# A change to a kernel

A Trainium2 kernel in raw Bass. Each change is traced through the code before it is run; then its result is given, and at the end why.

## The inputs

The reference program's inputs, by name, type and shape:

~~~text
x: float32 [16, 256, 256]
ctx_1024: float32 [16, 256, 256]
mask_BxSxS2_fk0: float32 [16, 256, 256]
L0_xattn_Wq: float32 [256, 256]
L0_xattn_bq: float32 [256]
L0_xattn_Wk: float32 [256, 256]
L0_xattn_bk: float32 [256]
L0_xattn_Wv: float32 [256, 256]
L0_xattn_bv: float32 [256]
L0_xattn_Wo: float32 [256, 256]
L0_xattn_bo: float32 [256]
L0_xattn_Wg: float32 [256, 256]
L0_xattn_bg: float32 [256]
L0_xattn_W1: float32 [1024, 256]
L0_xattn_b1: float32 [1024]
L0_xattn_W2: float32 [256, 1024]
L0_xattn_b2: float32 [256]
L0_xattn_g1: float32 [256]
L0_xattn_be1: float32 [256]
L0_xattn_g2: float32 [256]
L0_xattn_be2: float32 [256]
L1_xattn_ln1_s: float32 [256]
L1_xattn_ln1_b: float32 [256]
L1_xattn_sa_wq: float32 [256, 256]
L1_xattn_sa_wk: float32 [256, 256]
L1_xattn_sa_wv: float32 [256, 256]
L1_xattn_sa_wo: float32 [256, 256]
L1_xattn_ln2_s: float32 [256]
L1_xattn_ln2_b: float32 [256]
L1_xattn_ca_wq: float32 [256, 256]
L1_xattn_ca_wk: float32 [256, 256]
L1_xattn_ca_wv: float32 [256, 256]
L1_xattn_ca_wo: float32 [256, 256]
L1_xattn_ln3_s: float32 [256]
L1_xattn_ln3_b: float32 [256]
L1_xattn_mlp_w1: float32 [256, 1024]
L1_xattn_mlp_b1: float32 [1024]
L1_xattn_mlp_w2: float32 [1024, 256]
L1_xattn_mlp_b2: float32 [256]
~~~

## The kernel

This version passes the check below. Parts that the changes do not touch are left out, as marked.

~~~python
from contextlib import ExitStack
import concourse.bass as bass
from concourse import mybir
F32 = mybir.dt.float32
F32R = mybir.dt.float32r
BF16 = mybir.dt.bfloat16
ALU = mybir.AluOpType
ACT = mybir.ActivationFunctionType
AX_X = mybir.AxisListType.X
P = 128
B, S, D = 16, 256, 256
H, HD = 16, 16
FF = 1024
KC = D // P
TT = S // P
FT = FF // P
CH = 4
BLK = 32
NPASS = 3
MLP = (0, 2)
KEYED = (1, 2)
ALL = (0, 1, 2)
NTASK = NPASS * B
Q_PARTS = (0, 0, 1, 1, 0, 2)
K_PARTS = (0, 1, 0, 1, 2, 0)
NBLK = len(Q_PARTS)
ROWS = NBLK * HD
NSPLIT = 3
TOP = CH * NSPLIT
VW = HD + 1
HEAD = tuple(8 * (c // 2) + 2 * j + c % 2 for c in range(CH) for j in range(CH))
LN_EPS = (1e-5, 1e-6, 1e-6)
MASKED = 1e9
HUGE = 3e38
WQ, WK, WV, WO, WG = range(5)
C_LN, C_LN2, C_BQ, C_BK, C_B1, NCOL = 0, 12, 20, 22, 24, 40
R_BV, R_BO, R_BG, R_B2, NROW = 0, 1, 2, 3, 5
UNITS = (("a", 0, (WQ, WK, WV)), ("a", 0, (WO, WG)), ("w1", 0, ()), ("w2", 0, ()),
         ("a", 1, (WQ, WK, WV)), ("a", 1, (WO,)), ("w1", 1, ()), ("w2", 1, ()),
         ("a", 2, (WQ, WK, WV)), ("a", 2, (WO,)))
LAG = 3
T_LAG, E_LAG = 6, 7
PV_LAG = (8, 11, 11)
V_AT = 10
UNIT_AT = {(-2, 14): (0,), (-1, 13): (1,), (0, 3): (2,), (0, 12): (3,),
           (14, 12): (4,), (16, 13): (5,), (17, 9): (6,), (17, 14): (7,), (30, 12): (8,), (32, 13): (9,)}
UNIT_LOAD_AT = {(-2, 2): 0, (-1, 0): 1, (-1, 14): 2, (0, 5): 3, (1, 0): 4, (15, 0): 5, (17, 1): 6, (17, 11): 7,
                (18 - 1, 15): 8, (31, 0): 9}
UNIT_QKV, UNIT_O = {0: 0, 1: 4, 2: 8}, {0: 1, 1: 5, 2: 9}
GATE_AT, W2_AT = 12, (11, 12, 14)
O_AT = (13, 14, 13)
UNIT_W1, UNIT_W2 = {0: 2, 2: 6}, {0: 3, 2: 7}
class Task:
    def __init__(self, p, c, i=None):
        self.p, self.c, self.i, self.par = p, c, i, c % 2
        self.b = c if i is None else i * 2 + c
        self.first = i is None and c == 0
class Step:
    def __init__(self, s=None, p=0, j=0, i=None):
        self.s = s
        def at(off):
            if i is not None:
                return Task(p, 2 + j + off, i)
            return Task((s + off) // B, (s + off) % B) if 0 <= s + off < NTASK else None
        self.nxt2, self.nxt, self.cur = at(2), at(1), at(0)
        self.prev, self.old, self.older = at(-1), at(-2), at(-3)
def steps(eng, body):
    for s in range(-2, 2):
        body(Step(s))
    for p in range(NPASS):
        with eng.Fori(0, (B - 4) // 2) as i:
            for j in range(2):
                body(Step(p=p, j=j, i=i))
        for s in range(B * p + B - 2, B * p + B + 2):
            body(Step(s))
class Event:
    def __init__(self, sem, per=1, passes=ALL, credit=0):
        self.sem, self.per, self.passes, self.credit = sem, per, passes, credit
    def after(self, task, k=None):
        before = B * sum(q < task.p for q in self.passes)
        if task.p not in self.passes:
            return before * self.per + self.credit
        k = self.per if k is None else k
        const = (before + task.c) * self.per + k + self.credit
        return const if task.i is None else task.i * (2 * self.per) + const
class DmaEvent:
    def __init__(self, sems, dmas=1, passes=ALL, credit=0):
        self.sems, self.dmas, self.passes, self.credit = sems, dmas, passes, credit
    def of(self, task):
        return self.sems[task.par]
    def after(self, task):
        before = B * sum(q < task.p for q in self.passes)
        const = 16 * (self.dmas * ((before + task.c) // 2 + 1) + self.credit)
        return const if task.i is None else task.i * (16 * self.dmas) + const
def two_layers(nc, x, ctx, mask, wa, wm1, wm2, cols, rows, ident, out):
    with ExitStack() as es:
        def sb(name, shape, dt=F32):
            return es.enter_context(nc.sbuf_tensor(name, shape, dt))
        def sem(name):
            return es.enter_context(nc.semaphore(name))
        def ev(name, per=1, passes=ALL, credit=0):
            return Event(sem(name), per, passes, credit)
        def dev(name, dmas=1, passes=ALL, credit=0):
            return DmaEvent([sem(f"{name}_{i}") for i in range(2)], dmas, passes, credit)
# ... lines 105 to 109 left out
        cols_sb = sb("cols_sb", [P, NCOL])
# ... lines 111 to 116 left out
        tf_a, tf_b = sb("tf_a", [P, KC, S]), sb("tf_b", [P, KC, S])
        xt_hi, xt_lo = sb("xt_hi", [P, KC, S], F32R), sb("xt_lo", [P, KC, S], F32R)
        c_in = sb("c_in", [P, TT, D])
        ct_hl = sb("ct_hl", [P, 2, KC, S], F32R)
        ct_hi, ct_lo = ct_hl[:, 0], ct_hl[:, 1]
        q_f, k_f = sb("q_f", [P, KC, S]), sb("k_f", [P, KC, S])
        q_part, k_part = sb("q_part", [P, 3, KC, S], BF16), sb("k_part", [P, 3, KC, S], BF16)
# ... lines 124 to 127 left out
        top = sb("top", [P, 2, TT, CH])
        top_part = sb("top_part", [P, 2, TT, CH, NSPLIT], BF16)
        top_rest = sb("top_rest", [P, TT, CH])
        zeros = sb("zeros", [P, TT, CH])
# ... lines 132 to 143 left out
        x2t_hi, x2t_lo = sb("x2t_hi", [P, KC, S], F32R), sb("x2t_lo", [P, KC, S], F32R)
# ... lines 145 to 149 left out
        s_ps = es.enter_context(nc.psum_tensor("s_ps", [P, 2, 512], F32))
        t_ps = es.enter_context(nc.psum_tensor("t_ps", [P, 2, 512], F32))
        o_ps = es.enter_context(nc.psum_tensor("o_ps", [P, 512], F32))
        m_ps = es.enter_context(nc.psum_tensor("m_ps", [P, 512], F32))
        d_ps = es.enter_context(nc.psum_tensor("d_ps", [P, 2, 512], F32))
        x_mid = nc.dram_tensor("x_mid", (2, B, S, D), F32, kind="Internal").ap()
        ct_kept = nc.dram_tensor("ct_kept", (B, P, 2, KC, S), F32, kind="Internal").ap()
        parts = nc.dram_tensor("parts", (2, 2, 3, KC, HD, H // KC, S), BF16, kind="Internal").ap()
        def tokens(dram):
            return dram.rearrange("(t p) d -> p t d", p=P)
        passed = sem("passed")
# ... lines 161 to 163 left out
        ct_stored, ct_landed = dev("ct_stored", 1, (0,)), dev("ct_landed", 1, (2,))
        q_written, k_written = dev("q_written", KC), dev("k_written", KC)
        stacked, stored = dev("stacked", 2 * NBLK), dev("stored", credit=1)
        xt_mm, ct_mm, x2t_mm = ev("xt_mm"), ev("ct_mm", 1, (0,)), ev("x2t_mm", 1, MLP)
        q_mm, k_mm, v_mm = ev("q_mm"), ev("k_mm"), ev("v_mm")
        s_mm, t_mm, pv_mm = ev("s_mm", H), ev("t_mm", H, (0,)), ev("pv_mm", CH)
        top_mm, st_mm = ev("top_mm", CH, KEYED), ev("st_mm", H, KEYED)
        proj_mm = ev("proj_mm")
        w1_mm, w2_mm = ev("w1_mm", 4, MLP), ev("w2_mm", 1, MLP)
        xt_f, ct_f, x2t_f = ev("xt_f"), ev("ct_f", 1, (0,)), ev("x2t_f", 1, MLP)
        q_done, k_done = ev("q_done"), ev("k_done")
# ... lines 175 to 177 left out
        setup, chosen, zeroed = sem("setup"), sem("chosen"), sem("zeroed")
        causal_made, unit_hi, unit_lo = sem("causal_made"), sem("unit_hi"), sem("unit_lo")
        ln_stats, ln_mv, ln_ve, x_hat = ev("ln_stats"), ev("ln_mv"), ev("ln_ve"), ev("x_hat")
        ln2_stats, ln2_mv = ev("ln2_stats", 1, MLP), ev("ln2_mv", 1, MLP)
        ln2_ve, x2_hat_done = ev("ln2_ve", 1, MLP), ev("x2_hat_done", 1, MLP)
        xt_h, ct_h, x2t_h, ot_h = ev("xt_h"), ev("ct_h", 1, (0,)), ev("x2t_h", 1, MLP), ev("ot_h")
        q_p1, q_p2, k_p1, k_p2 = ev("q_p1"), ev("q_p2"), ev("k_p1"), ev("k_p2")
        v_done, u_done, pt_odd = ev("v_done"), ev("u_done", H), ev("pt_odd", H // 2, (0,))
        top_1, top_r, top_2, top_3 = (ev(f"top_{n}", CH, KEYED) for n in ("1", "r", "2", "3"))
        bias_done, rden_done, o_norm = ev("bias_done", 1, (0,)), ev("rden_done"), ev("o_norm")
# ... lines 188 to 193 left out
        def has(task, passes=ALL):
            return task is not None and task.p in passes
        def earlier_head(st, h, back):
            return (st.cur, h - back) if h >= back else (st.prev, h - back + H)
        def head_at(st, h, lag, passes):
            t, ht = earlier_head(st, h, lag)
            return (t, ht) if has(t, passes) else (None, 0)
        def chunk_at(st, h, back=0):
            for t, n in ((st.cur, h), (st.prev, h + H)):
                n -= (PV_LAG[t.p] if t else 0) + back
                if t and n % CH == 0 and 0 <= n < H:
                    return t, n // CH
            return None, 0
        def ring_free(eng, st, t, ht):
            back = (t, ht - 8) if ht >= 8 else (st.prev if t is st.cur else st.old, ht + 8)
            if back[0] and ht % CH < 2:
                eng.wait_ge(pv_mm.sem, pv_mm.after(back[0], back[1] // CH + 1))
# ... lines 211 to 239 left out
            def source(task):
                return x[task.b] if task.p == 0 else x_mid[task.p - 1, task.b]
# ... lines 242 to 333 left out
        def _(pe):
# ... lines 335 to 337 left out
            def product(dst, pairs, opens=True, closes=True):
                terms = [t for lh, ll, rh, rl in pairs for t in ((lh, rh), (lh, rl), (ll, rh))]
                for n, (lhs, rhs) in enumerate(terms):
                    last = mm(dst, lhs, rhs, start=(opens and n == 0), stop=(closes and n == len(terms) - 1))
                return last
            def flip(dst, src):
                for k in range(KC):
                    for t in range(TT):
                        last = nc.tensor.transpose(dst[:, k * S + t * P:k * S + (t + 1) * P],
                                                   src[:, t, k * P:(k + 1) * P], ident_sb[:, :])
                return last
            def features(bank, w, src_hi, src_lo):
                for m in range(KC):
                    c = slice(m * P, (m + 1) * P)
                    last = product(d_ps[:, bank, m * S:(m + 1) * S],
                                   [(w_hi[:, w, k, c], w_lo[:, w, k, c], src_hi[:, k, :], src_lo[:, k, :])
                                    for k in range(KC)])
                return last
            def bank_1_free(st):
                if st.nxt:
                    pe.wait_ge(v_done.sem, v_done.after(st.nxt))
                elif has(st.old, MLP):
                    pe.wait_ge(h_done.sem, h_done.after(st.old))
                else:
                    pe.wait_ge(x2_done.sem, x2_done.after(st.old))
            def by_token(bank, sources, opens=True, closes=True):
                for t in range(TT):
                    c = slice(t * P, (t + 1) * P)
                    last = product(d_ps[:, bank, t * D:(t + 1) * D],
                                   [(a_hi[:, k, c], a_lo[:, k, c], w_hi[:, w, k, :], w_lo[:, w, k, :])
                                    for a_hi, a_lo, w in sources for k in range(KC)],
                                   opens and t == 0, closes and t == TT - 1)
                return last
            def weights(task, units):
                if task.first:
                    pe.wait_ge(unit_hi, units[task.p] + 1)
                    pe.wait_ge(unit_lo, units[task.p] + 1)
# ... lines 375 to 386 left out
            def transposed_probs(t, h, st):
                pe.wait_ge(p_done.sem, p_done.after(t, h + 1))
                before, hb = (t, h - 2) if h >= 2 else (st.prev if t is st.cur else st.old, h + H - 2)
                if before and h % 2:
                    pe.wait_ge(pt_odd.sem, pt_odd.after(before, hb // 2 + 1))
                elif before:
                    pe.wait_ge(pt_even.sem, pt_even.after(before, hb // 2 + 1))
                for k in range(TT):
                    for q in range(TT):
                        c = k * S + q * P
                        last = nc.tensor.transpose(t_ps[:, h % 2, c:c + P],
                                                   prob[:, h % 4, q, k * P:(k + 1) * P], ident_sb[:, :])
                last.then_inc(t_mm.sem, 1)
            def top_rows(st, t, c):
                pe.wait_ge(top_3.sem, top_3.after(t, c + 1))
                before = st.prev if t is st.cur else st.old
                if c >= 2:
                    pe.wait_ge(o_done.sem, o_done.after(t, c - 1))
                else:
                    pe.wait_ge(o_done.sem, o_done.after(before, c + 3 if before.p else CH))
                for q in range(TT):
                    last = mm(o_ps[ROWS:ROWS + TOP, S + q * P:S + (q + 1) * P],
                              top_part[:, c % 2, q].rearrange("p j n -> p (j n)"), ident_bf[:, :],
                              start=True, stop=True, tile_position=(0, ROWS))
                last.then_inc(top_mm.sem, 1)
# ... lines 412 to 459 left out
            def slot(st, h):
                if has(st.cur):
                    scores(st, h)
                t, ht = head_at(st, h, LAG, (0,))
                if t:
                    transposed_probs(t, ht, st)
                t, ht = head_at(st, h, CH + 1, KEYED)
                if t and ht % CH == 0:
                    top_rows(st, t, ht // CH)
                if h == 1 and has(st.old, MLP):
# ... lines 470 to 474 left out
                    flip(m_ps, x2_hat).then_inc(x2t_mm.sem, 1)
                if h == 2 and has(st.nxt):
                    weights(st.nxt, UNIT_QKV)
                    pe.wait_ge(xt_h.sem, xt_h.after(st.nxt))
                    pe.wait_ge(xt_l.sem, xt_l.after(st.nxt))
                    if st.old:
                        pe.wait_ge(x2_done.sem, x2_done.after(st.old))
# ... lines 482 to 500 left out
                if 5 <= h <= 8 and has(st.old, MLP):
                    n = h - 5
                    if n == 0:
                        weights(st.old, UNIT_W1)
                        pe.wait_ge(x2t_h.sem, x2t_h.after(st.old))
                        pe.wait_ge(x2t_l.sem, x2t_l.after(st.old))
                        if st.nxt:
                            pe.wait_ge(k_done.sem, k_done.after(st.nxt))
# ... lines 509 to 528 left out
                    by_token(1, [(*kv, WV)]).then_inc(v_mm.sem, 1)
                if h == GATE_AT and has(st.prev, (0,)):
                    weights(st.prev, UNIT_O)
                    pe.wait_ge(ct_h.sem, ct_h.after(st.prev))
                    pe.wait_ge(ct_l.sem, ct_l.after(st.prev))
                    bank_1_free(st)
                    by_token(1, [(ct_hi, ct_lo, WG)], closes=False)
# ... lines 536 to 576 left out
        def _(act):
# ... lines 578 to 585 left out
            def probs(st, h):
                t = st.cur
                act.wait_ge(u_done.sem, u_done.after(t, h + 1))
                for q in range(TT):
                    last = nc.scalar.activation(prob[:, h % 4, q, :], prob[:, h % 4, q, :], ACT.Exp,
                                                bias=neg_max[:, h % 4, q:q + 1], scale=-1.0)
                last.then_inc(p_done.sem, 1)
            def keyed_probs(st, t, h):
                act.wait_ge(st_mm.sem, st_mm.after(t, h + 1))
                ring_free(act, st, t, h)
                n = 384 if t.p == 1 else 512
                nc.scalar.activation(prob_t[:, h % 8, 0:n], t_ps[:, h % 2, 0:n], ACT.Exp, scale=-1.0)\
                    .then_inc(e_done.sem, 1)
            def top_copies(t, c):
                act.wait_ge(top_mm.sem, top_mm.after(t, c + 1))
                first = HEAD[CH * c]
                rows = q_stack[ROWS:ROWS + TOP, t.par, first:first + 2 * CH - 1:2, :]
                nc.scalar.activation(rows, o_ps[ROWS:ROWS + TOP, S:2 * S].unsqueeze(1).to_broadcast([TOP, CH, S]),
                                     ACT.Copy).then_inc(top_row.sem, 1)
            def affine(dst, col_g, col_b, done):
                for k in range(KC):
                    last = nc.scalar.activation(dst[:, k, :], m_ps[:, k * S:(k + 1) * S], ACT.Identity,
                                                bias=cols_sb[:, col_b + k:col_b + k + 1],
                                                scale=cols_sb[:, col_g + k:col_g + k + 1])
                last.then_inc(done.sem, 1)
            def slot(st, h):
                t, ht = head_at(st, h, E_LAG, KEYED)
                if t:
                    keyed_probs(st, t, ht)
                t, ht = head_at(st, h, CH + 1, KEYED)
                if t and ht % CH == 0:
                    top_copies(t, ht // CH)
                if h == 2 and has(st.old, MLP):
                    act.wait_ge(x2t_mm.sem, x2t_mm.after(st.old))
                    if has(st.old, (0,)):
                        act.wait_ge(ct_h.sem, ct_h.after(st.old))
                        act.wait_ge(ct_l.sem, ct_l.after(st.old))
                    else:
                        act.wait_ge(x2t_l.sem, x2t_l.after(st.older if has(st.older, MLP) else Task(0, B - 1)))
                    c = C_LN2 + 4 * MLP.index(st.old.p)
                    affine(tf_b, c, c + 2, x2t_f)
                if h == 3 and has(st.nxt):
                    act.wait_ge(q_mm.sem, q_mm.after(st.nxt))
                    if st.cur:
                        act.wait_ge(q_p3.sem, q_p3.after(st.cur))
                    if st.nxt.p == 0:
                        for m in range(KC):
                            last = nc.scalar.activation(q_f[:, m, :], d_ps[:, 1, m * S:(m + 1) * S], ACT.Identity,
                                                        bias=cols_sb[:, C_BQ + m:C_BQ + m + 1], scale=-0.25)
                    else:
                        last = nc.scalar.activation(q_f[:, :, :], d_ps[:, 1, :].rearrange("p (m s) -> p m s", m=KC),
                                                    ACT.Copy, scale=-0.25)
                    last.then_inc(q_done.sem, 1)
                if h == 4 and has(st.nxt):
                    act.wait_ge(k_mm.sem, k_mm.after(st.nxt))
                    if st.cur:
                        act.wait_ge(k_p3.sem, k_p3.after(st.cur))
                    if st.nxt.p == 0:
                        for m in range(KC):
                            last = nc.scalar.activation(k_f[:, m, :], d_ps[:, 0, m * S:(m + 1) * S], ACT.Identity,
                                                        bias=cols_sb[:, C_BK + m:C_BK + m + 1])
                    else:
                        last = nc.scalar.activation(k_f[:, :, :], d_ps[:, 0, :].rearrange("p (m s) -> p m s", m=KC),
                                                    ACT.Copy)
                    last.then_inc(k_done.sem, 1)
                if h == 5 and has(st.prev, (0,)):
                    act.wait_ge(ct_mm.sem, ct_mm.after(st.prev))
                    if st.old:
                        act.wait_ge(x2t_h.sem, x2t_h.after(st.old))
                        act.wait_ge(x2t_l.sem, x2t_l.after(st.old))
                        act.wait_ge(ct_l.sem, ct_l.after(st.old))
                    nc.scalar.activation(tf_b[:, :, :], m_ps[:, :].rearrange("p (k s) -> p k s", k=KC), ACT.Copy)\
                        .then_inc(ct_f.sem, 1)
                if 6 <= h <= 9 and has(st.old, MLP):
                    n = h - 6
                    act.wait_ge(w1_mm.sem, w1_mm.after(st.old, n + 1))
# ... lines 662 to 669 left out
                if h == 14 and has(st.nxt2):
                    act.wait_ge(xt_mm.sem, xt_mm.after(st.nxt2))
                    if st.nxt:
                        act.wait_ge(xt_l.sem, xt_l.after(st.nxt))
                    c = C_LN + 4 * st.nxt2.p
                    affine(tf_a, c, c + 2, xt_f)
                t, ht = head_at(st, h, LAG, (0,))
                if t and ht % 2 == 0:
                    act.wait_ge(t_mm.sem, t_mm.after(t, ht + 1))
# ... lines 679 to 684 left out
        def _(dve):
# ... lines 686 to 691 left out
            v.tensor_copy(ident_bf[:, :], ident_sb[:, :]).then_inc(setup, 1)
            v.tensor_reduce(one_hot[ROWS:ROWS + TOP, :], ident_sb[ROWS:ROWS + TOP, ROWS:ROWS + TOP]
                            .rearrange("p (j n) -> p j n", n=NSPLIT), AX_X, ALU.add).then_inc(setup, 1)
            v.memset(zeros[:, :, :], 0.0).then_inc(zeroed, 1)
            dve.wait_ge(zeroed, 1)
            def score_guard(st, h):
                t = st.cur
                dve.wait_ge(s_mm.sem, s_mm.after(t, h + 1))
                if t.p == 2:
                    v.tensor_reduce(top[:, h // CH % 2, :, h % CH], s_ps[:, h % 2, :].rearrange("p (q k) -> p q k", q=TT),
                                    AX_X, ALU.min).then_inc(u_done.sem, 1)
                    return
                before, hb = earlier_head(st, h, 4)
                if has(before, (0,)):
                    dve.wait_ge(t_mm.sem, t_mm.after(before, hb + 1))
                if h == 0 and t.p == 0:
                    dve.wait_ge(bias_done.sem, bias_done.after(t))
                if h == 0 and t.first and t.p == 1:
                    dve.wait_ge(causal_made, 3)
                dve.sem_inc(passed, 1)
                for q in range(TT):
                    n = (q + 1) * P if t.p == 1 else S
                    bias = causal[:, q, 0:n] if t.p == 1 else bias_sb[:, t.par, q, 0:n]
                    least = top[:, h // CH % 2, q, h % CH:h % CH + 1] if t.p == 1 else neg_max[:, h % 4, q:q + 1]
                    last = v.tensor_tensor_reduce(prob[:, h % 4, q, 0:n], s_ps[:, h % 2, q * S:q * S + n], bias,
                                                  1.0, HUGE, ALU.add, ALU.min, least)
                last.then_inc(u_done.sem, 1)
            def top_split(st, t, c):
                dve.wait_ge(u_done.sem, u_done.after(t, CH * (c + 1)))
                before, cb = (t, c - 2) if c >= 2 else (st.prev if t is st.cur else st.old, c + 2)
                if has(before, KEYED):
                    dve.wait_ge(top_mm.sem, top_mm.after(before, cb + 1))
                src, part = top[:, c % 2], top_part[:, c % 2]
                v.tensor_tensor(part[:, :, :, 0], src, zeros[:, :, :], ALU.add).then_inc(top_1.sem, 1)
                dve.wait_ge(top_1.sem, top_1.after(t, c + 1))
                v.tensor_tensor(top_rest[:, :, :], src, part[:, :, :, 0], ALU.subtract).then_inc(top_r.sem, 1)
                dve.wait_ge(top_r.sem, top_r.after(t, c + 1))
                v.tensor_tensor(part[:, :, :, 1], top_rest[:, :, :], zeros[:, :, :], ALU.add).then_inc(top_2.sem, 1)
                dve.wait_ge(top_2.sem, top_2.after(t, c + 1))
                v.tensor_tensor(part[:, :, :, 2], top_rest[:, :, :], part[:, :, :, 1], ALU.subtract)\
                    .then_inc(top_3.sem, 1)
            def statistics(src, st_t, done):
                for t in range(TT):
                    last = v.bn_stats(st_t[:, t, :], src[:, t, :])
                last.then_inc(done.sem, 1)
# ... lines 737 to 744 left out
            def normalise(dst, src, mv_t, rstd_t, done):
                for t in range(TT):
                    last = v.tensor_scalar(dst[:, t, :], src[:, t, :], mv_t[:, t, 0:1], rstd_t[:, t:t + 1],
                                           ALU.subtract, ALU.mult)
                last.then_inc(done.sem, 1)
            def slot(st, h):
                t, ht = head_at(st, h, CH, KEYED)
                if t and ht % CH == 0:
                    top_split(st, t, ht // CH)
                if h == 9 and has(st.prev):
                    dve.wait_ge(o_done.sem, o_done.after(st.prev))
                    v.reciprocal(rden[:, :, :], o_q[:, :, :, HD]).then_inc(rden_done.sem, 1)
                    dve.wait_ge(rden_done.sem, rden_done.after(st.prev))
# ... lines 758 to 769 left out
                    if c == 0 and last:
                        dve.wait_ge(o_norm.sem, o_norm.after(last))
                    v.transpose(o_q[:, c].rearrange("p b w -> p (b w)"), o_ps[:, 0:S]).then_inc(o_done.sem, 1)
                if h == 10 and has(st.prev):
                    dve.wait_ge(o_norm.sem, o_norm.after(st.prev))
                    if st.old:
                        dve.wait_ge(ot_l.sem, ot_l.after(st.old))
                    v.transpose(o_f[:, :, :].rearrange("p k s -> p (k s)"),
                                o_n[:, :].rearrange("p k b w -> p (k b w)")).then_inc(ot_f.sem, 1)
                if h == 3 and has(st.old, MLP):
                    dve.wait_ge(x2t_f.sem, x2t_f.after(st.old))
                    v.tensor_copy(x2t_hi[:, :, :], tf_b[:, :, :]).then_inc(x2t_h.sem, 1)
                if h == 3 and has(st.nxt, (0,)):
                    dve.wait_ge(mask_landed.of(st.nxt), mask_landed.after(st.nxt))
                    v.tensor_scalar(bias_sb[:, st.nxt.par], bias_sb[:, st.nxt.par], 1.0, -MASKED,
                                    ALU.subtract, ALU.mult).then_inc(bias_done.sem, 1)
                if h == 4 and has(st.nxt):
                    dve.wait_ge(q_done.sem, q_done.after(st.nxt))
                    if st.cur:
                        dve.wait_ge(q_written.of(st.cur), q_written.after(st.cur))
                    v.tensor_copy(q_part[:, 0], q_f[:, :, :]).then_inc(q_p1.sem, 1)
                if h == 5 and has(st.nxt):
                    dve.wait_ge(k_done.sem, k_done.after(st.nxt))
                    if st.cur:
                        dve.wait_ge(k_written.of(st.cur), k_written.after(st.cur))
                    v.tensor_copy(k_part[:, 0], k_f[:, :, :]).then_inc(k_p1.sem, 1)
                    dve.wait_ge(q_r.sem, q_r.after(st.nxt))
                    v.tensor_copy(q_part[:, 1], q_f[:, :, :]).then_inc(q_p2.sem, 1)
                if h == 6 and has(st.nxt):
                    dve.wait_ge(k_r.sem, k_r.after(st.nxt))
                    v.tensor_copy(k_part[:, 1], k_f[:, :, :]).then_inc(k_p2.sem, 1)
                if h == 6 and has(st.prev, (0,)):
                    dve.wait_ge(ct_f.sem, ct_f.after(st.prev))
                    if st.old:
                        dve.wait_ge(proj_mm.sem, proj_mm.after(st.old))
                        dve.wait_ge(ct_stored.of(st.old), ct_stored.after(st.old))
                    v.tensor_copy(ct_hi[:, :, :], tf_b[:, :, :]).then_inc(ct_h.sem, 1)
                if 7 <= h <= 10 and has(st.old, MLP):
                    n = h - 7
                    dve.wait_ge(h_done.sem, h_done.after(st.old, n + 1))
                    v.tensor_copy(h_hi[:, 2 * n:2 * n + 2, :], h_f[:, n % 2]).then_inc(h_h.sem, 1)
                if h == 10 and has(st.prev):
                    dve.wait_ge(ot_f.sem, ot_f.after(st.prev))
                    if st.old:
                        dve.wait_ge(proj_mm.sem, proj_mm.after(st.old))
# ... lines 815 to 878 left out
                    dve.wait_ge(t_mm.sem, t_mm.after(t, ht + 1))
                    ring_free(dve, st, t, ht)
                    v.tensor_copy(prob_t[:, ht % 8], t_ps[:, 1, :]).then_inc(pt_odd.sem, 1)
                if h == 15 and has(st.nxt2):
                    dve.wait_ge(xt_f.sem, xt_f.after(st.nxt2))
                    if st.nxt:
                        dve.wait_ge(v_mm.sem, v_mm.after(st.nxt))
                    v.tensor_copy(xt_hi[:, :, :], tf_a[:, :, :]).then_inc(xt_h.sem, 1)
                if st.s is not None:
                    for u in UNIT_AT.get((st.s, h), ()):
                        dve.wait_ge(unit_landed, 16 * (u + 1))
# ... lines 890 to 895 left out
        def _(pool):
# ... lines 897 to 903 left out
            pool.wait_ge(causal_made, 4)
            g.affine_select(out=later[:, :], in_=later[:, :], compare_op=ALU.is_ge, fill=MASKED, base=0,
                            pattern=[[1, P]], channel_multiplier=-1).then_inc(causal_made, 1)
            pool.wait_ge(const_landed, 48)
            g.tensor_tensor(rows_sb[:, R_BO, :], rows_sb[:, R_BO, :], rows_sb[:, R_BG, :], ALU.add)\
                .then_inc(causal_made, 1)
            pool.wait_ge(causal_made, 6)
            def sub(dst, a, b, done):
                if b.dtype == F32R:
                    b = b.bitcast(F32)
                g.tensor_tensor(dst, a, b, ALU.subtract).then_inc(done, 1)
            def per_token(row):
                return rows_sb[:, row, :].unsqueeze(1).to_broadcast([P, TT, D])
            def slot(st, h):
                if h == 15 and has(st.nxt2):
                    pool.wait_ge(xt_h.sem, xt_h.after(st.nxt2))
                    sub(xt_lo[:, :, :], tf_a[:, :, :], xt_hi[:, :, :], xt_l.sem)
                if h == 3 and has(st.old, MLP):
                    pool.wait_ge(x2t_h.sem, x2t_h.after(st.old))
                    sub(x2t_lo[:, :, :], tf_b[:, :, :], x2t_hi[:, :, :], x2t_l.sem)
                if h == 4 and has(st.nxt):
                    pool.wait_ge(q_p1.sem, q_p1.after(st.nxt))
                    sub(q_f[:, :, :], q_f[:, :, :], q_part[:, 0], q_r.sem)
                if h == 5 and has(st.nxt):
                    pool.wait_ge(k_p1.sem, k_p1.after(st.nxt))
                    sub(k_f[:, :, :], k_f[:, :, :], k_part[:, 0], k_r.sem)
                    pool.wait_ge(q_p2.sem, q_p2.after(st.nxt))
                    sub(q_part[:, 2], q_f[:, :, :], q_part[:, 1], q_p3.sem)
                if h == 6 and has(st.nxt):
                    pool.wait_ge(k_p2.sem, k_p2.after(st.nxt))
                    sub(k_part[:, 2], k_f[:, :, :], k_part[:, 1], k_p3.sem)
                if h == 6 and has(st.prev, (0,)):
                    pool.wait_ge(ct_h.sem, ct_h.after(st.prev))
                    sub(ct_lo[:, :, :], tf_b[:, :, :], ct_hi[:, :, :], ct_l.sem)
                if 7 <= h <= 10 and has(st.old, MLP):
                    n = h - 7
                    pool.wait_ge(h_h.sem, h_h.after(st.old, n + 1))
                    sub(h_lo[:, 2 * n:2 * n + 2, :], h_f[:, n % 2], h_hi[:, 2 * n:2 * n + 2, :], h_l.sem)
                if h == 10 and has(st.prev, (0,)):
                    pool.wait_ge(res_landed.of(st.prev), res_landed.after(st.prev))
                    g.tensor_tensor(x_res[:, :, :], x_res[:, :, :], per_token(R_BO), ALU.add).then_inc(res_done.sem, 1)
                if h == 10 and has(st.prev):
                    pool.wait_ge(ot_h.sem, ot_h.after(st.prev))
                    sub(ot_lo[:, :, :], o_f[:, :, :], ot_hi[:, :, :], ot_l.sem)
                if h == 12 and has(st.old, MLP):
                    pool.wait_ge(x2_hat_done.sem, x2_hat_done.after(st.old))
                    r = R_B2 + MLP.index(st.old.p)
                    g.tensor_tensor(x2[:, st.old.par], x2[:, st.old.par], per_token(r), ALU.add)\
                        .then_inc(x2b_done.sem, 1)
                if h == 10 and has(st.nxt2):
                    pool.wait_ge(ln_ve.sem, ln_ve.after(st.nxt2))
                    if st.nxt:
                        pool.wait_ge(x_hat.sem, x_hat.after(st.nxt))
                    g.tensor_tensor(rstd[:, :], ve[:, :], minus_half[:, :], ALU.pow).then_inc(ln_rstd.sem, 1)
                if h == 14 and has(st.prev, MLP):
                    pool.wait_ge(ln2_ve.sem, ln2_ve.after(st.prev))
                    g.tensor_tensor(rstd2[:, :], ve2[:, :], minus_half[:, :], ALU.pow).then_inc(ln2_rstd.sem, 1)
                if st.s is not None:
                    for u in UNIT_AT.get((st.s, h), ()):
                        pool.wait_ge(unit_hi, u + 1)
                        _, place, hi, lo = unit_io(u)
                        sub(lo, place, hi, unit_lo)
            steps(pool, lambda st: [slot(st, h) for h in range(H)])
def kernel(**inputs):
# ... lines 968 to 990 left out
    args = [nc.dram_tensor(k, v.shape, mybir.dt.from_np(v.dtype), kind="ExternalInput").ap() for k, v in arrays.items()]
    out = nc.dram_tensor("out", (B, S, D), F32, kind="ExternalOutput").ap()
# ... lines 993 to 996 left out
~~~

## The check

Each version is built for the chip and then run in the instruction-level simulator with its race detector on. The run must end, and the outputs must be finite and agree with the reference within bounds. A version can fail by a data race, a semaphore race, a deadlock, NaN or inf, wrong values, a read of memory that it has not written, or a refusal by the build. The simulator fills memory that was never written with NaN and refuses most reads of bytes that still belong to an earlier tile. The race detector takes semaphore waits and drains, with what follows from them, as order. Queue order serves between TensorE's matmuls and transposes, except in the row-tile case below; on another engine it does not order a compute instruction's write after an earlier compute instruction's read, whatever the distance. It also counts as data races, when nothing orders them, two engines on one PSUM bank and 32-partition quadrant, reads included; two matmuls from different row tiles of one tiling mode into one bank and quadrant; and two Pool instructions in which different Q7 cores both read or both write the same 16 partitions, the cores being counted from each operand's start partition. A wait on an engine's compute instruction covers its earlier compute instructions. Most reads of SBUF or PSUM bytes last written under another tensor's name are refused, padding included.

## Change 1, to the kernel above

~~~diff
--- before.py
+++ after.py
@@ -39,8 +39,8 @@
          ("a", 1, (WQ, WK, WV)), ("a", 1, (WO,)), ("w1", 1, ()), ("w2", 1, ()),
          ("a", 2, (WQ, WK, WV)), ("a", 2, (WO,)))
 LAG = 3
-T_LAG, E_LAG = 6, 7
-PV_LAG = (8, 11, 11)
+R_LAG, T_LAG, E_LAG = 6, 7, 8
+PV_LAG = (8, 12, 12)
 V_AT = 10
 UNIT_AT = {(-2, 14): (0,), (-1, 13): (1,), (0, 3): (2,), (0, 12): (3,),
            (14, 12): (4,), (16, 13): (5,), (17, 9): (6,), (17, 14): (7,), (30, 12): (8,), (32, 13): (9,)}
@@ -180,8 +180,8 @@
         ln_stats, ln_mv, ln_ve, x_hat = ev("ln_stats"), ev("ln_mv"), ev("ln_ve"), ev("x_hat")
         ln2_stats, ln2_mv = ev("ln2_stats", 1, MLP), ev("ln2_mv", 1, MLP)
         ln2_ve, x2_hat_done = ev("ln2_ve", 1, MLP), ev("x2_hat_done", 1, MLP)
-        xt_h, ct_h, x2t_h, ot_h = ev("xt_h"), ev("ct_h", 1, (0,)), ev("x2t_h", 1, MLP), ev("ot_h")
-        q_p1, q_p2, k_p1, k_p2 = ev("q_p1"), ev("q_p2"), ev("k_p1"), ev("k_p2")
+        ot_h = ev("ot_h")
+        q_p2, k_p2 = ev("q_p2"), ev("k_p2")
         v_done, u_done, pt_odd = ev("v_done"), ev("u_done", H), ev("pt_odd", H // 2, (0,))
         top_1, top_r, top_2, top_3 = (ev(f"top_{n}", CH, KEYED) for n in ("1", "r", "2", "3"))
         bias_done, rden_done, o_norm = ev("bias_done", 1, (0,)), ev("rden_done"), ev("o_norm")
@@ -463,7 +463,7 @@
                 t, ht = head_at(st, h, LAG, (0,))
                 if t:
                     transposed_probs(t, ht, st)
-                t, ht = head_at(st, h, CH + 1, KEYED)
+                t, ht = head_at(st, h, R_LAG, KEYED)
                 if t and ht % CH == 0:
                     top_rows(st, t, ht // CH)
                 if h == 1 and has(st.old, MLP):
@@ -475,7 +475,7 @@
                     flip(m_ps, x2_hat).then_inc(x2t_mm.sem, 1)
                 if h == 2 and has(st.nxt):
                     weights(st.nxt, UNIT_QKV)
-                    pe.wait_ge(xt_h.sem, xt_h.after(st.nxt))
+                    pe.wait_ge(xt_f.sem, xt_f.after(st.nxt))
                     pe.wait_ge(xt_l.sem, xt_l.after(st.nxt))
                     if st.old:
                         pe.wait_ge(x2_done.sem, x2_done.after(st.old))
@@ -502,7 +502,7 @@
                     n = h - 5
                     if n == 0:
                         weights(st.old, UNIT_W1)
-                        pe.wait_ge(x2t_h.sem, x2t_h.after(st.old))
+                        pe.wait_ge(x2t_f.sem, x2t_f.after(st.old))
                         pe.wait_ge(x2t_l.sem, x2t_l.after(st.old))
                         if st.nxt:
                             pe.wait_ge(k_done.sem, k_done.after(st.nxt))
@@ -529,7 +529,7 @@
                     by_token(1, [(*kv, WV)]).then_inc(v_mm.sem, 1)
                 if h == GATE_AT and has(st.prev, (0,)):
                     weights(st.prev, UNIT_O)
-                    pe.wait_ge(ct_h.sem, ct_h.after(st.prev))
+                    pe.wait_ge(ct_f.sem, ct_f.after(st.prev))
                     pe.wait_ge(ct_l.sem, ct_l.after(st.prev))
                     bank_1_free(st)
                     by_token(1, [(ct_hi, ct_lo, WG)], closes=False)
@@ -602,60 +602,69 @@
                 rows = q_stack[ROWS:ROWS + TOP, t.par, first:first + 2 * CH - 1:2, :]
                 nc.scalar.activation(rows, o_ps[ROWS:ROWS + TOP, S:2 * S].unsqueeze(1).to_broadcast([TOP, CH, S]),
                                      ACT.Copy).then_inc(top_row.sem, 1)
-            def affine(dst, col_g, col_b, done):
-                for k in range(KC):
-                    last = nc.scalar.activation(dst[:, k, :], m_ps[:, k * S:(k + 1) * S], ACT.Identity,
-                                                bias=cols_sb[:, col_b + k:col_b + k + 1],
-                                                scale=cols_sb[:, col_g + k:col_g + k + 1])
+            def affine(high, dst, col_g, col_b, done):
+                for out_t in (high, dst):
+                    for k in range(KC):
+                        last = nc.scalar.activation(out_t[:, k, :], m_ps[:, k * S:(k + 1) * S], ACT.Identity,
+                                                    bias=cols_sb[:, col_b + k:col_b + k + 1],
+                                                    scale=cols_sb[:, col_g + k:col_g + k + 1])
                 last.then_inc(done.sem, 1)
             def slot(st, h):
                 t, ht = head_at(st, h, E_LAG, KEYED)
                 if t:
                     keyed_probs(st, t, ht)
-                t, ht = head_at(st, h, CH + 1, KEYED)
+                t, ht = head_at(st, h, R_LAG, KEYED)
                 if t and ht % CH == 0:
                     top_copies(t, ht // CH)
                 if h == 2 and has(st.old, MLP):
                     act.wait_ge(x2t_mm.sem, x2t_mm.after(st.old))
                     if has(st.old, (0,)):
-                        act.wait_ge(ct_h.sem, ct_h.after(st.old))
                         act.wait_ge(ct_l.sem, ct_l.after(st.old))
                     else:
                         act.wait_ge(x2t_l.sem, x2t_l.after(st.older if has(st.older, MLP) else Task(0, B - 1)))
                     c = C_LN2 + 4 * MLP.index(st.old.p)
-                    affine(tf_b, c, c + 2, x2t_f)
+                    affine(x2t_hi, tf_b, c, c + 2, x2t_f)
                 if h == 3 and has(st.nxt):
                     act.wait_ge(q_mm.sem, q_mm.after(st.nxt))
                     if st.cur:
                         act.wait_ge(q_p3.sem, q_p3.after(st.cur))
-                    if st.nxt.p == 0:
-                        for m in range(KC):
-                            last = nc.scalar.activation(q_f[:, m, :], d_ps[:, 1, m * S:(m + 1) * S], ACT.Identity,
-                                                        bias=cols_sb[:, C_BQ + m:C_BQ + m + 1], scale=-0.25)
-                    else:
-                        last = nc.scalar.activation(q_f[:, :, :], d_ps[:, 1, :].rearrange("p (m s) -> p m s", m=KC),
-                                                    ACT.Copy, scale=-0.25)
+                        act.wait_ge(q_written.of(st.cur), q_written.after(st.cur))
+                    act.sem_inc(passed, 1)
+                    for dst in (q_part[:, 0], q_f[:, :, :]):
+                        if st.nxt.p == 0:
+                            for m in range(KC):
+                                last = nc.scalar.activation(dst[:, m, :], d_ps[:, 1, m * S:(m + 1) * S], ACT.Identity,
+                                                            bias=cols_sb[:, C_BQ + m:C_BQ + m + 1], scale=-0.25)
+                        else:
+                            last = nc.scalar.activation(dst, d_ps[:, 1, :].rearrange("p (m s) -> p m s", m=KC),
+                                                        ACT.Copy, scale=-0.25)
                     last.then_inc(q_done.sem, 1)
                 if h == 4 and has(st.nxt):
                     act.wait_ge(k_mm.sem, k_mm.after(st.nxt))
                     if st.cur:
                         act.wait_ge(k_p3.sem, k_p3.after(st.cur))
-                    if st.nxt.p == 0:
-                        for m in range(KC):
-                            last = nc.scalar.activation(k_f[:, m, :], d_ps[:, 0, m * S:(m + 1) * S], ACT.Identity,
-                                                        bias=cols_sb[:, C_BK + m:C_BK + m + 1])
-                    else:
-                        last = nc.scalar.activation(k_f[:, :, :], d_ps[:, 0, :].rearrange("p (m s) -> p m s", m=KC),
-                                                    ACT.Copy)
+                        act.wait_ge(k_written.of(st.cur), k_written.after(st.cur))
+                    act.sem_inc(passed, 1)
+                    for dst in (k_part[:, 0], k_f[:, :, :]):
+                        if st.nxt.p == 0:
+                            for m in range(KC):
+                                last = nc.scalar.activation(dst[:, m, :], d_ps[:, 0, m * S:(m + 1) * S], ACT.Identity,
+                                                            bias=cols_sb[:, C_BK + m:C_BK + m + 1])
+                        else:
+                            last = nc.scalar.activation(dst, d_ps[:, 0, :].rearrange("p (m s) -> p m s", m=KC),
+                                                        ACT.Copy)
                     last.then_inc(k_done.sem, 1)
                 if h == 5 and has(st.prev, (0,)):
                     act.wait_ge(ct_mm.sem, ct_mm.after(st.prev))
                     if st.old:
-                        act.wait_ge(x2t_h.sem, x2t_h.after(st.old))
                         act.wait_ge(x2t_l.sem, x2t_l.after(st.old))
                         act.wait_ge(ct_l.sem, ct_l.after(st.old))
-                    nc.scalar.activation(tf_b[:, :, :], m_ps[:, :].rearrange("p (k s) -> p k s", k=KC), ACT.Copy)\
-                        .then_inc(ct_f.sem, 1)
+                        act.wait_ge(proj_mm.sem, proj_mm.after(st.old))
+                        act.wait_ge(ct_stored.of(st.old), ct_stored.after(st.old))
+                    turned = m_ps[:, :].rearrange("p (k s) -> p k s", k=KC)
+                    act.sem_inc(passed, 1)
+                    nc.scalar.activation(ct_hi[:, :, :], turned, ACT.Copy)
+                    nc.scalar.activation(tf_b[:, :, :], turned, ACT.Copy).then_inc(ct_f.sem, 1)
                 if 6 <= h <= 9 and has(st.old, MLP):
                     n = h - 6
                     act.wait_ge(w1_mm.sem, w1_mm.after(st.old, n + 1))
@@ -671,8 +680,9 @@
                     act.wait_ge(xt_mm.sem, xt_mm.after(st.nxt2))
                     if st.nxt:
                         act.wait_ge(xt_l.sem, xt_l.after(st.nxt))
+                        act.wait_ge(v_mm.sem, v_mm.after(st.nxt))
                     c = C_LN + 4 * st.nxt2.p
-                    affine(tf_a, c, c + 2, xt_f)
+                    affine(xt_hi, tf_a, c, c + 2, xt_f)
                 t, ht = head_at(st, h, LAG, (0,))
                 if t and ht % 2 == 0:
                     act.wait_ge(t_mm.sem, t_mm.after(t, ht + 1))
@@ -692,8 +702,6 @@
             v.tensor_copy(ident_bf[:, :], ident_sb[:, :]).then_inc(setup, 1)
             v.tensor_reduce(one_hot[ROWS:ROWS + TOP, :], ident_sb[ROWS:ROWS + TOP, ROWS:ROWS + TOP]
                             .rearrange("p (j n) -> p j n", n=NSPLIT), AX_X, ALU.add).then_inc(setup, 1)
-            v.memset(zeros[:, :, :], 0.0).then_inc(zeroed, 1)
-            dve.wait_ge(zeroed, 1)
             def score_guard(st, h):
                 t = st.cur
                 dve.wait_ge(s_mm.sem, s_mm.after(t, h + 1))
@@ -716,20 +724,6 @@
                     last = v.tensor_tensor_reduce(prob[:, h % 4, q, 0:n], s_ps[:, h % 2, q * S:q * S + n], bias,
                                                   1.0, HUGE, ALU.add, ALU.min, least)
                 last.then_inc(u_done.sem, 1)
-            def top_split(st, t, c):
-                dve.wait_ge(u_done.sem, u_done.after(t, CH * (c + 1)))
-                before, cb = (t, c - 2) if c >= 2 else (st.prev if t is st.cur else st.old, c + 2)
-                if has(before, KEYED):
-                    dve.wait_ge(top_mm.sem, top_mm.after(before, cb + 1))
-                src, part = top[:, c % 2], top_part[:, c % 2]
-                v.tensor_tensor(part[:, :, :, 0], src, zeros[:, :, :], ALU.add).then_inc(top_1.sem, 1)
-                dve.wait_ge(top_1.sem, top_1.after(t, c + 1))
-                v.tensor_tensor(top_rest[:, :, :], src, part[:, :, :, 0], ALU.subtract).then_inc(top_r.sem, 1)
-                dve.wait_ge(top_r.sem, top_r.after(t, c + 1))
-                v.tensor_tensor(part[:, :, :, 1], top_rest[:, :, :], zeros[:, :, :], ALU.add).then_inc(top_2.sem, 1)
-                dve.wait_ge(top_2.sem, top_2.after(t, c + 1))
-                v.tensor_tensor(part[:, :, :, 2], top_rest[:, :, :], part[:, :, :, 1], ALU.subtract)\
-                    .then_inc(top_3.sem, 1)
             def statistics(src, st_t, done):
                 for t in range(TT):
                     last = v.bn_stats(st_t[:, t, :], src[:, t, :])
@@ -748,10 +742,7 @@
                                            ALU.subtract, ALU.mult)
                 last.then_inc(done.sem, 1)
             def slot(st, h):
-                t, ht = head_at(st, h, CH, KEYED)
-                if t and ht % CH == 0:
-                    top_split(st, t, ht // CH)
-                if h == 9 and has(st.prev):
+                if h == 10 and has(st.prev):
                     dve.wait_ge(o_done.sem, o_done.after(st.prev))
                     v.reciprocal(rden[:, :, :], o_q[:, :, :, HD]).then_inc(rden_done.sem, 1)
                     dve.wait_ge(rden_done.sem, rden_done.after(st.prev))
@@ -776,34 +767,16 @@
                         dve.wait_ge(ot_l.sem, ot_l.after(st.old))
                     v.transpose(o_f[:, :, :].rearrange("p k s -> p (k s)"),
                                 o_n[:, :].rearrange("p k b w -> p (k b w)")).then_inc(ot_f.sem, 1)
-                if h == 3 and has(st.old, MLP):
-                    dve.wait_ge(x2t_f.sem, x2t_f.after(st.old))
-                    v.tensor_copy(x2t_hi[:, :, :], tf_b[:, :, :]).then_inc(x2t_h.sem, 1)
                 if h == 3 and has(st.nxt, (0,)):
                     dve.wait_ge(mask_landed.of(st.nxt), mask_landed.after(st.nxt))
                     v.tensor_scalar(bias_sb[:, st.nxt.par], bias_sb[:, st.nxt.par], 1.0, -MASKED,
                                     ALU.subtract, ALU.mult).then_inc(bias_done.sem, 1)
-                if h == 4 and has(st.nxt):
-                    dve.wait_ge(q_done.sem, q_done.after(st.nxt))
-                    if st.cur:
-                        dve.wait_ge(q_written.of(st.cur), q_written.after(st.cur))
-                    v.tensor_copy(q_part[:, 0], q_f[:, :, :]).then_inc(q_p1.sem, 1)
                 if h == 5 and has(st.nxt):
-                    dve.wait_ge(k_done.sem, k_done.after(st.nxt))
-                    if st.cur:
-                        dve.wait_ge(k_written.of(st.cur), k_written.after(st.cur))
-                    v.tensor_copy(k_part[:, 0], k_f[:, :, :]).then_inc(k_p1.sem, 1)
                     dve.wait_ge(q_r.sem, q_r.after(st.nxt))
                     v.tensor_copy(q_part[:, 1], q_f[:, :, :]).then_inc(q_p2.sem, 1)
                 if h == 6 and has(st.nxt):
                     dve.wait_ge(k_r.sem, k_r.after(st.nxt))
                     v.tensor_copy(k_part[:, 1], k_f[:, :, :]).then_inc(k_p2.sem, 1)
-                if h == 6 and has(st.prev, (0,)):
-                    dve.wait_ge(ct_f.sem, ct_f.after(st.prev))
-                    if st.old:
-                        dve.wait_ge(proj_mm.sem, proj_mm.after(st.old))
-                        dve.wait_ge(ct_stored.of(st.old), ct_stored.after(st.old))
-                    v.tensor_copy(ct_hi[:, :, :], tf_b[:, :, :]).then_inc(ct_h.sem, 1)
                 if 7 <= h <= 10 and has(st.old, MLP):
                     n = h - 7
                     dve.wait_ge(h_done.sem, h_done.after(st.old, n + 1))
@@ -879,11 +852,6 @@
                     dve.wait_ge(t_mm.sem, t_mm.after(t, ht + 1))
                     ring_free(dve, st, t, ht)
                     v.tensor_copy(prob_t[:, ht % 8], t_ps[:, 1, :]).then_inc(pt_odd.sem, 1)
-                if h == 15 and has(st.nxt2):
-                    dve.wait_ge(xt_f.sem, xt_f.after(st.nxt2))
-                    if st.nxt:
-                        dve.wait_ge(v_mm.sem, v_mm.after(st.nxt))
-                    v.tensor_copy(xt_hi[:, :, :], tf_a[:, :, :]).then_inc(xt_h.sem, 1)
                 if st.s is not None:
                     for u in UNIT_AT.get((st.s, h), ()):
                         dve.wait_ge(unit_landed, 16 * (u + 1))
@@ -904,6 +872,8 @@
             pool.wait_ge(causal_made, 4)
             g.affine_select(out=later[:, :], in_=later[:, :], compare_op=ALU.is_ge, fill=MASKED, base=0,
                             pattern=[[1, P]], channel_multiplier=-1).then_inc(causal_made, 1)
+            g.memset(zeros[:, :, :], 0.0).then_inc(zeroed, 1)
+            pool.wait_ge(zeroed, 1)
             pool.wait_ge(const_landed, 48)
             g.tensor_tensor(rows_sb[:, R_BO, :], rows_sb[:, R_BO, :], rows_sb[:, R_BG, :], ALU.add)\
                 .then_inc(causal_made, 1)
@@ -914,18 +884,35 @@
                 g.tensor_tensor(dst, a, b, ALU.subtract).then_inc(done, 1)
             def per_token(row):
                 return rows_sb[:, row, :].unsqueeze(1).to_broadcast([P, TT, D])
+            def top_split(st, t, c):
+                pool.wait_ge(u_done.sem, u_done.after(t, CH * (c + 1)))
+                before, cb = (t, c - 2) if c >= 2 else (st.prev if t is st.cur else st.old, c + 2)
+                if has(before, KEYED):
+                    pool.wait_ge(top_mm.sem, top_mm.after(before, cb + 1))
+                src, part = top[:, c % 2], top_part[:, c % 2]
+                g.tensor_tensor(part[:, :, :, 0], src, zeros[:, :, :], ALU.add).then_inc(top_1.sem, 1)
+                pool.wait_ge(top_1.sem, top_1.after(t, c + 1))
+                g.tensor_tensor(top_rest[:, :, :], src, part[:, :, :, 0], ALU.subtract).then_inc(top_r.sem, 1)
+                pool.wait_ge(top_r.sem, top_r.after(t, c + 1))
+                g.tensor_tensor(part[:, :, :, 1], top_rest[:, :, :], zeros[:, :, :], ALU.add).then_inc(top_2.sem, 1)
+                pool.wait_ge(top_2.sem, top_2.after(t, c + 1))
+                g.tensor_tensor(part[:, :, :, 2], top_rest[:, :, :], part[:, :, :, 1], ALU.subtract)\
+                    .then_inc(top_3.sem, 1)
             def slot(st, h):
+                t, ht = head_at(st, h, CH, KEYED)
+                if t and ht % CH == 0:
+                    top_split(st, t, ht // CH)
                 if h == 15 and has(st.nxt2):
-                    pool.wait_ge(xt_h.sem, xt_h.after(st.nxt2))
+                    pool.wait_ge(xt_f.sem, xt_f.after(st.nxt2))
                     sub(xt_lo[:, :, :], tf_a[:, :, :], xt_hi[:, :, :], xt_l.sem)
                 if h == 3 and has(st.old, MLP):
-                    pool.wait_ge(x2t_h.sem, x2t_h.after(st.old))
+                    pool.wait_ge(x2t_f.sem, x2t_f.after(st.old))
                     sub(x2t_lo[:, :, :], tf_b[:, :, :], x2t_hi[:, :, :], x2t_l.sem)
                 if h == 4 and has(st.nxt):
-                    pool.wait_ge(q_p1.sem, q_p1.after(st.nxt))
+                    pool.wait_ge(q_done.sem, q_done.after(st.nxt))
                     sub(q_f[:, :, :], q_f[:, :, :], q_part[:, 0], q_r.sem)
                 if h == 5 and has(st.nxt):
-                    pool.wait_ge(k_p1.sem, k_p1.after(st.nxt))
+                    pool.wait_ge(k_done.sem, k_done.after(st.nxt))
                     sub(k_f[:, :, :], k_f[:, :, :], k_part[:, 0], k_r.sem)
                     pool.wait_ge(q_p2.sem, q_p2.after(st.nxt))
                     sub(q_part[:, 2], q_f[:, :, :], q_part[:, 1], q_p3.sem)
@@ -933,7 +920,7 @@
                     pool.wait_ge(k_p2.sem, k_p2.after(st.nxt))
                     sub(k_part[:, 2], k_f[:, :, :], k_part[:, 1], k_p3.sem)
                 if h == 6 and has(st.prev, (0,)):
-                    pool.wait_ge(ct_h.sem, ct_h.after(st.prev))
+                    pool.wait_ge(ct_f.sem, ct_f.after(st.prev))
                     sub(ct_lo[:, :, :], tf_b[:, :, :], ct_hi[:, :, :], ct_l.sem)
                 if 7 <= h <= 10 and has(st.old, MLP):
                     n = h - 7
~~~

### Trace

1. The diff, hunk by hunk.
- Constants: new `R_LAG = 6`; `T_LAG` 6→7, `E_LAG` 7→8, keyed `PV_LAG` 11→12. Pass 0 keeps 8.
- Events: `xt_h`, `ct_h`, `x2t_h`, `q_p1`, `k_p1` removed.
- TensorE: `top_rows` at `R_LAG`; waits on `*_h` become waits on `*_f` for xt, x2t and ct.
- ScalarE: `affine` writes the F32R high part and then the fp32 tensor; the q, k and ct copies write `q_part[:, 0]`, `k_part[:, 0]`, `ct_hi` too. New waits: `q_written`, `k_written`, `proj_mm`, `ct_stored`, `v_mm`; `sem_inc(passed, 1)` three times.
- VectorE: zeros memset, `top_split` and the five high-part copies removed; the `rden` block moves from `h == 9` to `h == 10`.
- Pool: zeros memset, `top_split`, and waits on `*_f`, `q_done`, `k_done`.

2. `x2t_hi`, written by ScalarE at h=2. Readers of the old bytes are the w1 matmuls and Pool's `x2t_lo` subtraction. ScalarE waits `x2t_mm.after(st.old)`; that flip is issued at h=1, after the previous step's w1 matmuls, so the wait covers them. The Pool read: `ct_l.after(st.old)` in pass 0 is Pool's h=6 work of the previous step, later than its h=3 subtraction; in pass 2 the `x2t_l` wait covers it directly. Closed.

3. `xt_hi` at h=14. The readers are q, k and v products of `st.nxt` and Pool's subtraction. The added `v_mm.after(st.nxt)` covers the products (v is issued at h=10, last of the three) and `xt_l.after(st.nxt)` covers Pool. Closed.

4. `q_part[:, 0]` at h=3. Could it overwrite bytes a DMA is still reading? `act.wait_ge(q_written.of(st.cur), ...)` stands before it, and `q_p3` covers Pool's reads. Then `q_part[:, 1]` on VectorE waits `q_r`, which follows `q_done`, which follows the `q_written` wait; the removed VectorE wait is inherited. The same chain holds for k through `k_r`.

5. `ct_hi` at h=5. `proj_mm.after(st.old)` covers the gate product of the old task, `ct_stored` the store, `ct_l` Pool's read. Both copies read `m_ps` after `ct_mm`, and `ct_f` is attached to the second, so it covers the first. Closed.

6. Operands: ScalarE reads PSUM and writes SBUF, and Pool's `top_split` touches only `top`, `top_part`, `top_rest` and `zeros`, all SBUF. The Trainium skill's GPSIMD page warns that one Pool instruction reading another core's partitions needs a wait; here each operand covers the same 128 partitions, and each dependent pair has a wait anyway. `passed` has no printed waiter.

7. Top rows, new slots. Chunk c is taken at slot 4c+6. For c=0 `o_done.after(before, 3)` needs the previous task's chunk 2: the PV product at h=4 (n = 4+16-12 = 8). For c=1, slot 10 needs chunk 3, whose product is at h=8. For c=2, slot 14 needs the task's own chunk 0, product at 12. Each precedes on TensorE.

8. The `rden` block. It waits `o_done.after(st.prev)` and reads `o_q[:, :, :, HD]`. Keyed tasks: chunk 3's product is at h=8 now, so a transpose one slot later falls at h=9, and h=10 suits it. What does this do to pass 0, whose `PV_LAG` stayed 8?

9. The back value given to `chunk_at` for VectorE's `v.transpose(o_q[:, c]..., o_ps[:, 0:S])` is in left-out lines. It can be bounded from the passing code. Before the change a keyed chunk 3 was transposed at 7+back, and the `rden` block at h=9 stood ahead of the transpose block in `slot`, waiting for all four; so back ≤ 1. With a natural reading of `last` as the task before, pass 0's chunk 0 of `st.cur` is transposed at 8+back and waits `o_norm.after(last)`. Before the change `o_norm` of `st.prev` came from the h=9 block, so 8+back ≥ 9. Hence back = 1.

10. By hand, pass 0, s=1: cur is task 1, prev is task 0. At h=9 VectorE finds n = 9-8-1 = 0, chunk 0 of task 1. The lines are
`if c == 0 and last: dve.wait_ge(o_norm.sem, o_norm.after(last))`.
For task 0 the value is 1. `o_norm` for task 0 needs `rden`, since the normalisation follows `rden_done`, and `v.reciprocal(rden...)` of task 0 is now under `if h == 10 and has(st.prev)`, later in the same VectorE program. Before the change the h=9 reciprocal stood earlier in the same slot, so the value was reached.

11. Can another engine raise `o_norm`? The line that produces it is left out, but whichever engine runs it, it needs the reciprocals, and only VectorE at h=10 makes them. VectorE's stream is in order, so it stands at the h=9 wait with `o_norm` at 0. Task 0 itself at s=0 had no earlier task and passed.

12. Could `last` name an older task, so that the wait passes? Then the h=9 transpose would overwrite `o_q[:, 0]` of task 0 before the h=10 reciprocal reads it, and the values would be wrong. No reading consistent with back=1 makes pass 0 sound. TensorE then starves as well.

13. Weighing: the high-part moves and `top_split` close by their waits. The shifted `rden` block fits keyed passes but falls one slot behind pass 0's chunk 0 at its second task, on every schedule. The forecast is a deadlock on VectorE at s=1, h=9, with wrong values as the lesser alternative if the left-out `last` differs.

Verdict before the run: it deadlocks (chance of passing: 6 in 100).

### Result

The version deadlocked.

~~~text
DeadlockException: Deadlock detected!
simulate(): machine quiescent with 15 timeline(s) still parked — deadlock:
  Core 0: DVE waits for an instruction of its own.
  The program has branches, so an instruction said to be still to come may never run.
  Core 0: DVE is stuck at I-9885 (StreamTranspose, kernel.py:763): o_norm (Sem173) is 0 and must be >= 1. DVE I-9899 (TensorTensor, kernel.py:752) would add 1, but comes 11 instructions after this wait, on the same engine; 17 more instructions would add to it.
  Core 0: PE is stuck at I-1574 (Matmult, kern
~~~

## Trying a fix

Step 10 found this: DVE I-9885 (StreamTranspose, line 763) is the chunk 0 transpose needing `o_norm` 1, and DVE I-9899 (TensorTensor, line 752) comes 11 instructions later. The slot must follow `st.prev.p`: 9 for pass 0, 10 for keyed tasks.

~~~diff
--- before.py
+++ after.py
@@ -743,5 +743,5 @@
                 last.then_inc(done.sem, 1)
             def slot(st, h):
-                if h == 10 and has(st.prev):
+                if has(st.prev) and h == (10 if st.prev.p else 9):
                     dve.wait_ge(o_done.sem, o_done.after(st.prev))
                     v.reciprocal(rden[:, :, :], o_q[:, :, :, HD]).then_inc(rden_done.sem, 1)
~~~

Pass 0 likely transposes chunk 3 at slot 5 and the next chunk 0 at slot 9, so the block at 9 stands between them. Keyed tasks do so at 9 and 13, so slot 10 fits, ahead of the `o_f` transpose. The semaphore counts stay the same. The Pool reads of `top` are ordered before its rewriting through `top_3`, `top_rows` and a later `s_mm`. Left-out lines, with their bank order and new lags, are the remaining risk. Chance of passing: 85 in 100.

The patched version passed the check.

The run confirms that slot 9 for pass 0 and slot 10 for keyed tasks end the deadlock (not run on a chip). The patch cures the fault: the reciprocals again precede the wait that needs them. Pass 0 only gives up the later slot and goes back to its old one; the keyed shift and the other hunks stay, none of them tested alone. The transpose slots rest on left-out lines.

## Why change 1 failed

A wait cannot be met by a later instruction of its own in-order stream. The rule comes from the code and the run. Before the change, the block at h=9 stood ahead of the transpose in the same slot. A chip would hang too (not run): the Trainium skill's TensorE page says that VectorE's queue is strict FIFO, and its hang page lists unsatisfiable waits as a cause.

The trace in hindsight. Steps 9 and 10 decided it, and they hold: one slot between product and transpose, then a reciprocal one slot after the wait that needs it.

Steps 9 to 11 rested on left-out lines (the transpose's back value, `last`, the adder of `o_norm`). The message settles two: the awaited value shows that `last` is task 0, and the adder is on VectorE. That the patched version passes with the pass 0 block at h=9 agrees with the back value. Step 12's alternative of wrong values did not arise. Its remark that TensorE starves is likely right, as PE is also stuck at a Matmult, but the printed text stops before naming what it waits for.

To carry over. When a block that raises a semaphore moves to a later slot of an in-order engine, compare its new place with the first wait in the same stream that needs that raise, separately for each pass whose lag differs.
